# A change to a kernel

A Trainium2 kernel in raw Bass. Each change is traced through the code before it is run; then its result is given, and at the end why.

## The inputs

The reference program's inputs, by name, type and shape:

~~~text
x: float32 [16, 128, 128]
cond_8: float32 [16, 8]
L0_cond_W_base: float32 [128, 128]
L0_cond_b_base: float32 [128]
L0_cond_As: float32 [8, 16, 128]
L0_cond_Bs: float32 [8, 128, 16]
L0_attn_Wq: float32 [128, 128]
L0_attn_Wk: float32 [128, 128]
L0_attn_Wv: float32 [128, 128]
L0_attn_Wg: float32 [128, 128]
L0_attn_Wo: float32 [128, 128]
L0_attn_gamma: float32 [128]
L0_attn_beta: float32 [128]
L0_cond2_W_up: float32 [8, 256, 128]
L0_cond2_b_up: float32 [8, 256]
L0_cond2_W_gate: float32 [8, 256, 128]
L0_cond2_b_gate: float32 [8, 256]
L0_cond2_W_down: float32 [8, 128, 256]
L0_cond2_b_down: float32 [8, 128]
L0_ffn_router_w: float32 [8, 128]
L0_ffn_w1: float32 [8, 512, 128]
L0_ffn_b1: float32 [8, 512]
L0_ffn_w2: float32 [8, 128, 512]
L0_ffn_b2: float32 [8, 128]
~~~

## The kernel

This version passes the check below. Parts that the changes do not touch are left out, as marked.

~~~python
from contextlib import ExitStack
import numpy as np
import concourse.bass as bass
from concourse import mybir
F32 = mybir.dt.float32
BF16 = mybir.dt.bfloat16
I32 = mybir.dt.int32
U32 = mybir.dt.uint32
ALU = mybir.AluOpType
ACT = mybir.ActivationFunctionType
AX_X = mybir.AxisListType.X
P = 128
NB = 16
E = 8
NH = 16
GB = 4
NG = NB // GB
GT = GB * P
NT = NB * P
H2 = 256
FF = 512
FC = FF // P
TOPK = 2
LN_EPS = 1e-5
LORA_SCALE = 2.0
ROW = P + 2
REGION = NT + P
DUMMY = E * REGION
JOBS = (NT * TOPK + E * (P - 1)) // P
RING = 3
NOWHERE = 1 << 20
BUG, BDO, B2O, NBIAS = 0, E * 2 * H2, E * (2 * H2 + P), E * (2 * H2 + 2 * P)
C_BEFORE = P + E * 32
C_RANKS = C_BEFORE + P
C_ROUTER = C_RANKS + 2 * E
C_COLS = C_ROUTER + E
C_BIAS = C_COLS + 3
SMALL = C_BIAS + NBIAS // P
assert JOBS % RING == 0
def adaln_attn_ffn_kernel(nc, xT, w_first, w_rest, w_upgate, w_down, w_1, w_2, small, cond_row, cond_T,
                          dest, job_no, out):
    v_rows = nc.dram_tensor("v_rows", [NG, P, GT], F32).ap()
    bias_rows = nc.dram_tensor("bias_rows", [3, NBIAS], BF16).ap()
    routed = nc.dram_tensor("routed", [DUMMY + P, ROW], F32).ap()
    mixed = nc.dram_tensor("mixed", [TOPK * NT, P], F32).ap()
    with ExitStack() as ctx:
        def sb(name, shape, dt=F32):
            return ctx.enter_context(nc.sbuf_tensor(name, shape, dt))
        def sem(name):
            return ctx.enter_context(nc.semaphore(name))
        x_sb = sb("x_sb", [P, NT])
        wf = sb("wf", [P, 2 * P])
        wr = sb("wr", [P, 6 * P])
        wug = sb("wug", [P, E * 2 * H2])
        wd = sb("wd", [P, E * 2 * P])
        w1j = sb("w1j", [P, RING, FF + FC])
        w2 = sb("w2", [P, E * FC * P])
        crow_w = sb("crow_w", [1, NB, E])
        ccol = sb("ccol", [P, NB])
# ... lines 60 to 62 left out
        brow = sb("brow", [P, NBIAS], BF16)
        small_sb = sb("small_sb", [P, SMALL])
        ident = small_sb[:, 0:P]
        sel = small_sb[:, P:P + E * 32].rearrange("p (e c) -> p e c", e=E)
        bef_f = small_sb[:, C_BEFORE:C_BEFORE + P]
        rk = small_sb[:, C_RANKS:C_RANKS + 2 * E].rearrange("p (a e) -> p a e", a=2)
        wrt = small_sb[:, C_ROUTER:C_ROUTER + E]
        cols = small_sb[:, C_COLS:C_COLS + 3]
        b_in = small_sb[:, C_BIAS:SMALL]
        bef = sb("bef", [P, P], BF16)
        ones = sb("ones", [P, P], BF16)
        dst = sb("dst", [P, NB, TOPK], U32)
# ... lines 75 to 80 left out
        prod = sb("prod", [P, E, GT])
# ... lines 82 to 89 left out
        x1T = sb("x1T", [P, GT])
        cmax = sb("cmax", [1, NB])
        ceq = sb("ceq", [1, NB, E])
        crk = sb("crk", [1, NB])
        cexp = sb("cexp", [1, NB], I32)
        silu_sb = sb("silu_sb", [P, 2, H2])
        hid = sb("hid", [P, 2, H2])
        hidT = sb("hidT", [P, 2, H2])
        c_sb = sb("c_sb", [P, GT])
        cT = sb("cT", [P, GT])
        rows = sb("rows", [P, GB, TOPK, ROW])
        x1 = sb("x1", [P, NB, P])
        lg = sb("lg", [P, GB, E])
        lg2 = sb("lg2", [P, GB, E])
# ... lines 104 to 111 left out
        wdiff = sb("wdiff", [P, GB])
        M = sb("M", [P, GB, E], BF16)
        Mpre = sb("Mpre", [P, GB + 1, E], BF16)
        slot_f = sb("slot_f", [P, TOPK, GB])
        slot = sb("slot", [P, TOPK, GB], U32)
        cnt = sb("cnt", [1, E])
        ctiles = sb("ctiles", [1, E])
        cmp16 = sb("cmp16", [1, E, NB])
# ... lines 120 to 127 left out
        jwex = sb("jwex", [1, JOBS], I32)
# ... lines 129 to 131 left out
        late = state[:, :, :, :].rearrange("p g e t -> p (g e t)")
# ... lines 133 to 148 left out
        bank = [ctx.enter_context(nc.psum_tensor(f"bank{i}", [P, GT], F32)) for i in range(8)]
        B_XC, B_HK, B_A, B_Q, B_Y = bank[0:5]
        B_ROW, B_W = bank[5:7], bank[7]
        J_H, J_X, J_O = bank[0:3], bank[3], bank[4:7]
        names = """s_x0 s_x s_wf s_wr s_cond s_small s_crow s_late s_ugd s_w2 s_bias_out s_bias_rows s_pad s_padrow s_vst s_scatter s_out
            ones_ready brow_zero before_ready bias_split expert_ready ccol_ready
            pe_h pe_xc pe_v pe_k pe_g pe_q pe_y pe_yt pe_zt pe_o
            act_hs act_xc act_v act_k act_a act_y act_sd act_zn
# ... lines 157 to 161 left out
        S = {n: sem(n) for n in names}
        s_vload = [sem(f"s_vload{e}") for e in range(E)]
        s_job = [sem(f"s_job{r}") for r in range(RING)]
        s_put_idx = [sem(f"s_put_idx{r}") for r in range(RING)]
        s_put_res = [sem(f"s_put_res{r}") for r in range(RING)]
        s_put = [sem(f"s_put{r}") for r in range(RING)]
        s_w1j = [sem(f"s_w1j{r}") for r in range(RING)]
        s_y = [sem(f"s_y{g}") for g in range(NG)]
        block = ctx.enter_context(nc.Block())
        def grp(g):
            return bass.ds(g * GT, GT)
        def pad_experts(eng, half):
            eng.wait_ge(S["pads_ready"], 1)
            with eng.Fori(half * (E // 2), (half + 1) * (E // 2)) as e:
                r = eng.value_load(padr[0:1, bass.ds(e, 1)], min_val=0, max_val=DUMMY - P)
                eng.dma_start(routed[bass.ds(r, P), :], pad[:, :]).then_inc(S["s_padrow"], 16)
        def load_results(eng, k, y):
            for r in range(RING):
# ... lines 180 to 184 left out
        def _(sp):
            sp.dma_start(wf[:, :], w_first).then_inc(S["s_wf"], 16)
            sp.dma_start(x_sb[:, 0:GT], xT[:, 0:GT]).then_inc(S["s_x0"], 16)
            sp.dma_start(wr[:, :], w_rest).then_inc(S["s_wr"], 16)
            sp.dma_start(x_sb[:, GT:NT], xT[:, GT:NT]).then_inc(S["s_x"], 16)
            sp.dma_start(wug[:, :], w_upgate).then_inc(S["s_ugd"], 16)
            sp.dma_start(wd[:, :], w_down).then_inc(S["s_ugd"], 16)
            def spread_v(g, used):
                sp.wait_ge(S["act_v"], g + 1)
                sp.dma_start(v_rows[bass.ds(g, 1), :, :].rearrange("g p t -> p (g t)"), v_sb[:, :]).then_inc(S["s_vst"], 16)
                sp.wait_ge(S["s_vst"], g * 16 + 16)
                for e in range(E):
                    if used is not None:
                        sp.wait_ge(S["prod_ready"], used * E + e + 1)
                    src = v_rows[bass.ds(g, 1), :, :].rearrange("g (h e) t -> (g h) e t", e=E)[:, e, :]
                    sp.dma_start(state[:, bass.ds(g % 2, 1), e, :].rearrange("p g t -> p (g t)"),
                                 src.unsqueeze(1).broadcast_to([NH, E, GT])).then_inc(s_vload[e], 16)
            spread_v(0, None)
            spread_v(1, None)
            sp.dma_start(w2[:, :], w_2).then_inc(S["s_w2"], 16)
            def rows_sent(n):
                sp.wait_ge(S["s_scatter"], n * (16 * GB * TOPK))
                sp.sem_inc(S["rows_free"], 1)
            spread_v(2, 0)
            with sp.Fori(1, NG - 2) as g:
                spread_v(g + 2, g)
                rows_sent(g)
            rows_sent(NG - 2)
            rows_sent(NG - 1)
            sp.wait_ge(S["s_pad"], 3)
            sp.dma_start(routed[DUMMY:DUMMY + P, :], pad[:, :]).then_inc(S["s_padrow"], 16)
            pad_experts(sp, 0)
            def load_weights(j, r, used):
                e = sp.value_load(jwex[0:1, bass.ds(j, 1)], min_val=0, max_val=E - 1)
                if used is not None:
                    sp.wait_ge(S["gelu_done"], used)
                sp.dma_start(w1j[:, r, :], w_1[bass.ds(e, 1), :, :].rearrange("e p f -> p (e f)")).then_inc(s_w1j[r], 16)
            def load_rows(j, r, free):
                row = sp.value_load(jrow[0:1, bass.ds(j, 1)], min_val=0, max_val=DUMMY)
                if free is not None:
                    sp.wait_ge(S["jin_free"], free)
                sp.dma_start(jin[:, r, :], routed[bass.ds(row, P), :]).then_inc(s_job[r], 16)
            sp.wait_ge(S["jobs_ready"], 1)
            for r in range(RING):
                load_weights(r, r, None)
            sp.wait_ge(S["s_padrow"], 16 * (E + 1))
            sp.wait_ge(S["s_scatter"], 16 * NB * TOPK)
            for r in range(RING):
                load_rows(r, r, None)
            with sp.Fori(0, JOBS // RING - 1) as t:
# ... lines 235 to 244 left out
        def _(pool):
# ... lines 246 to 252 left out
            def key_value(g):
                half = g % 2 if isinstance(g, int) else pool.snap(g % 2)
                pool.wait_ge(S["act_k"], g + 1)
                for e in range(E):
                    pool.wait_ge(s_vload[e], g * 16 + 16)
                    st = state[:, bass.ds(half, 1), e, :].rearrange("p g t -> p (g t)")
                    pool.tensor_tensor(st, st, k_sb[:, grp(g)], ALU.mult).then_inc(S["kv_ready"], 1)
            def scatter(groups):
                pool.wait_ge(S["brow_zero"], 1)
                pool.wait_ge(S["slot_ready"], groups)
                pool.wait_ge(S["rows_ready"], groups)
                for i in range(GB):
                    for k in range(TOPK):
                        pool.indirect_dma_start(
                            out=routed, out_offset=bass.IndirectOffsetOnAxis(ap=slot[:, k, i:i + 1], axis=0),
                            in_=rows[:, i, k, :], in_offset=None,
                            bounds_check=DUMMY - 1, oob_is_err=False).then_inc(S["s_scatter"], 16)
            pool.wait_ge(S["s_bias_out"], 16)
            pool.wait_ge(S["brow_zero"], 1)
            pool.dma_start(brow[0:3, :], bias_rows).then_inc(S["s_bias_rows"], 16)
            for g in range(3):
                key_value(g)
            with pool.Fori(1, NG - 2) as g:
                key_value(g + 2)
                scatter(g)
            for n in range(NG - 2, NG + 1):
                scatter(n)
            with pool.Fori(1, JOBS // RING + 1) as n:
                for r in range(RING):
                    pool.wait_ge(S["brow_zero"], 1)
# ... lines 283 to 289 left out
        def _(act):
# ... lines 291 to 321 left out
            def root(g):
                act.wait_ge(S["var_ready"], g + 1)
                act.activation(sd[:, :], var[:, :], ACT.Sqrt).then_inc(S["act_sd"], 1)
            def take_z(g):
                act.wait_ge(S["pe_zt"], g + 1)
                act.activation(zn[:, :], B_Y[:, :], ACT.Identity, bias=cols[:, 2:3], scale=cols[:, 1:2]).then_inc(S["act_zn"], 1)
            def silu(g, n):
                act.wait_ge(S["pe_ug"], g * GB + n + 1)
                act.activation(silu_sb[:, n % 2, :], B_ROW[n % 2][:, 0:H2], ACT.Silu).then_inc(S["silu_done"], 1)
            def take_hidT(g, n):
                act.wait_ge(S["pe_ht"], g * GB + n + 1)
                act.activation(hidT[:, n % 2, :], B_ROW[n % 2][:, 0:H2], ACT.Copy).then_inc(S["hidT_ready"], 1)
            def take_c(g, n):
                act.wait_ge(S["pe_c"], g * GB + n + 1)
                act.activation(c_sb[:, n * P:(n + 1) * P], B_ROW[n % 2][:, 0:P], ACT.Copy).then_inc(S["c_ready"], 1)
            def take_cT(g):
                act.wait_ge(S["pe_ct"], g + 1)
                act.activation(cT[:, :], B_W[:, :], ACT.Copy).then_inc(S["cT_ready"], 1)
            def take_x1(g):
                act.wait_ge(S["pe_x1"], g + 1)
                act.activation(x1[:, bass.ds(g * GB, GB), :].rearrange("p b d -> p (b d)"),
                               B_Y[:, :], ACT.Copy).then_inc(S["x1_copied"], 1)
            def row_values(g):
                act.wait_ge(S["c_ready"], g * GB + GB)
                act.wait_ge(S["rows_free"], g + 1)
                for k in range(TOPK):
                    act.activation(rows[:, :, k, 0:P], c_sb[:, :].rearrange("p (b d) -> p b d", d=P), ACT.Copy)
            def row_weights(g):
                act.wait_ge(S["wdiff_ready"], g + 1)
                for k in range(TOPK):
                    last = act.activation(rows[:, :, k, P + 1:ROW].rearrange("p b o -> p (b o)"), wdiff[:, :],
                                          ACT.Sigmoid, scale=1.0 if k == 1 else -1.0)
                last.then_inc(S["rows_ready"], 1)
            def step(g, first, recurs, ahead):
                if recurs:
                    gate(g + 1)
# ... lines 358 to 387 left out
            act.sem_inc(S["rows_free"], 1)
# ... lines 389 to 396 left out
            with act.Fori(1, NG - 2) as g:
                step(g, False, True, True)
            step(NG - 2, False, True, False)
            step(NG - 1, False, False, False)
            for n in range(2, GB):
                take_hidT(NG - 1, n)
            for n in range(2, GB):
                take_c(NG - 1, n)
            take_cT(NG - 1)
            row_values(NG - 1)
            row_weights(NG - 1)
            act.wait_ge(S["s_pad"], 3)
            pad_experts(act, 1)
            def gelu(j, r, used):
                act.wait_ge(S["pe_jh"], j + 1)
                if used is not None:
                    act.wait_ge(S["pe_jo"], used)
                for c in range(FC):
                    last = act.activation(actT[:, r, c * P:(c + 1) * P], J_H[r][:, c * P:(c + 1) * P], ACT.Gelu,
                                          bias=w1j[:, r, FF + c:FF + c + 1])
                last.then_inc(S["gelu_done"], 1)
            for r in range(RING):
                gelu(r, r, None)
            with act.Fori(1, JOBS // RING) as t:
                for r in range(RING):
# ... lines 422 to 424 left out
        def _(dve):
            def chain(name, base):
                done = [base]
                def link(ins):
                    done[0] = done[0] + 1
                    ins.then_inc(S[name], 1)
                    dve.wait_ge(S[name], done[0])
                return link
# ... lines 433 to 459 left out
                    dve.tensor_tensor(prod[:, e, :], st, B_Q[:, :], ALU.mult).then_inc(S["prod_ready"], 1)
# ... lines 461 to 466 left out
            def units(g, lo, hi):
                for e in range(lo, hi):
                    if e < E:
                        unit(g, False, e)
                    unit(g, True, e - 1)
            NORM_LINKS, ROUTE_LINKS = 2, 17
# ... lines 473 to 484 left out
            def norm_apply(g, link):
# ... lines 486 to 490 left out
                last.then_inc(S["z_ready"], 1)
            def residual(g):
                dve.wait_ge(S["pe_o"], g + 1)
                dve.tensor_tensor(x1T[:, :], x_sb[:, grp(g)], B_Y[:, :], ALU.add).then_inc(S["x1_ready"], 1)
            def hidden(g, n):
                dve.wait_ge(S["silu_done"], g * GB + n + 1)
                dve.tensor_tensor(hid[:, n % 2, :], silu_sb[:, n % 2, :], B_ROW[n % 2][:, H2:2 * H2],
                                  ALU.mult).then_inc(S["hid_ready"], 1)
            def spread(ap):
                return ap.unsqueeze(2).broadcast_to([P, GB, E])
            def route(g, link):
                dve.wait_ge(S["pe_l"], g + 1)
                dve.tensor_copy(lg[:, :, :].rearrange("p b e -> p (b e)"), B_W[:, 0:GB * E]).then_inc(S["lg_copied"], 1)
                dve.wait_ge(S["lg_copied"], g + 1)
                for scores, most, onehot in ((lg, m1, oh1), (lg2, m2, oh2)):
                    link(dve.reduce_max(most[:, :], scores[:, :, :], AX_X))
                    link(dve.tensor_tensor(eq[:, :, :], scores[:, :, :], spread(most[:, :]), ALU.is_equal))
                    link(dve.tensor_tensor(eq[:, :, :], eq[:, :, :], rk[:, 0:1, :].broadcast_to([P, GB, E]), ALU.mult))
                    link(dve.reduce_max(rr[:, :], eq[:, :, :], AX_X))
                    link(dve.tensor_tensor(onehot[:, :, :], rk[:, 0:1, :].broadcast_to([P, GB, E]), spread(rr[:, :]), ALU.is_equal))
                    if scores is lg:
                        link(dve.scalar_tensor_tensor(lg2[:, :, :].rearrange("p b e -> p (b e)"),
                                                      oh1[:, :, :].rearrange("p b e -> p (b e)"), -3.0e38,
                                                      lg[:, :, :].rearrange("p b e -> p (b e)"), ALU.mult, ALU.add))
            def choose(g, link):
                dve.tensor_tensor(wdiff[:, :], m2[:, :], m1[:, :], ALU.subtract).then_inc(S["wdiff_ready"], 1)
                dve.tensor_tensor(M[:, :, :], oh1[:, :, :], oh2[:, :, :], ALU.add)
                link(dve.tensor_copy(Mpre[:, 0, :], Mpre[:, GB, :]))
                for i in range(GB):
                    ins = dve.tensor_tensor(Mpre[:, i + 1, :], Mpre[:, i, :], M[:, i, :], ALU.add)
                    if i < GB - 1:
                        link(ins)
                    else:
                        ins.then_inc(S["chosen"], 1)
            def place(g, link):
                dve.wait_ge(S["pe_rank"], g + 1)
                dve.tensor_tensor(rank[:, :, :], B_W[:, 0:GB * E].rearrange("p (b e) -> p b e", e=E),
                                  rk[:, 1:2, :].broadcast_to([P, GB, E]), ALU.add).then_inc(S["placed"], 1)
                dve.wait_ge(S["placed"], g + 1)
                dve.tensor_tensor(pick[:, 0, :, :], rank[:, :, :], oh1[:, :, :], ALU.mult)
                link(dve.tensor_tensor(pick[:, 1, :, :], rank[:, :, :], oh2[:, :, :], ALU.mult))
                link(dve.reduce_sum(slot_f[:, :, :], pick[:, :, :, :], AX_X))
                dve.wait_ge(S["rows_free"], g + 1)
                dve.tensor_copy(rows[:, :, :, P:P + 1].bitcast(U32).rearrange("p b k o -> p b (k o)"),
                                dst[:, bass.ds(g * GB, GB), :])
                dve.tensor_copy(slot[:, :, :], slot_f[:, :, :]).then_inc(S["slot_ready"], 1)
            def step(g, first, recurs):
                norm_link = chain("norm_chain", g * NORM_LINKS)
                route_link = chain("route_chain", (g - 1) * ROUTE_LINKS)
# ... lines 540 to 556 left out
                    choose(g - 1, route_link)
                hidden(g, 1)
                if recurs:
                    units(g + 1, 5, 7)
                if not first:
                    place(g - 1, route_link)
                if recurs:
                    units(g + 1, 7, E + 1)
            start_states(0)
            units(0, 1, E + 1)
            dve.wait_ge(S["s_late"], 32)
            step(0, True, True)
            with dve.Fori(1, NG - 1) as g:
                step(g, False, True)
            step(NG - 1, False, False)
            route_link = chain("route_chain", (NG - 1) * ROUTE_LINKS)
            hidden(NG - 1, 2)
            hidden(NG - 1, 3)
            route(NG - 1, route_link)
            choose(NG - 1, route_link)
            place(NG - 1, route_link)
            dve.wait_ge(S["pe_cnt"], 1)
            link(dve.tensor_copy(cnt[:, :], B_W[0:1, 0:E]))
            link(dve.tensor_tensor(padf[:, :], cnt[:, :], rk[0:1, 1, :], ALU.add))
# ... lines 581 to 596 left out
            dve.tensor_scalar(jwex[:, :], jex[:, :], float(E - 1), None, ALU.min).then_inc(S["jobs_ready"], 1)
# ... lines 598 to 630 left out
        def _(pe):
            def w(k):
                return wr[:, k * P:(k + 1) * P]
# ... lines 634 to 641 left out
            def project_vk(g, which):
                if which == 0:
                    pe.wait_ge(S["act_xc"], g + 1)
                    pe.matmul(B_XC[:, :], w(1), xc[:, :], start=True, stop=True).then_inc(S["pe_v"], 1)
                else:
                    pe.matmul(B_HK[:, :], w(2), xc[:, :], start=True, stop=True).then_inc(S["pe_k"], 1)
            def gate_q(g):
                pe.wait_ge(S["prod_ready"], g * E)
                pe.matmul(B_A[:, :], w(3), xc[:, :], start=True, stop=True).then_inc(S["pe_g"], 1)
                pe.matmul(B_Q[:, :], w(4), xc[:, :], start=True, stop=True).then_inc(S["pe_q"], 1)
            def reduce_y(g, first):
                if not first:
                    pe.wait_ge(S["x1_copied"], g)
                for r in range(2):
                    pe.wait_ge(S["prod_ready"], g * E + 4 * (r + 1))
                    for j in range(4):
                        e = 4 * r + j
                        last = pe.matmul(B_Y[32 * j:32 * j + 32, :], sel[:, e, :], prod[:, e, :],
                                         start=(r == 0), stop=(r == 1))
                last.then_inc(S["pe_y"], 1)
            def up_gate(g, n):
                if n >= 2:
                    pe.wait_ge(S["c_ready"], g * GB + n - 1)
                e = pe.value_load(cexp[0:1, bass.ds(g * GB + n, 1)], min_val=0, max_val=E - 1)
                pe.matmul(B_ROW[n % 2][:, :], x1T[:, n * P:(n + 1) * P], wug[:, bass.ds(e * (2 * H2), 2 * H2)],
                          start=True, stop=False)
                pe.matmul(B_ROW[n % 2][:, :], ones[:, :], brow[:, bass.ds(e * (2 * H2) + BUG, 2 * H2)],
                          start=False, stop=True).then_inc(S["pe_ug"], 1)
                return e
            def hidden_T(g, n):
                pe.wait_ge(S["hid_ready"], g * GB + n + 1)
                for c in range(2):
                    last = pe.transpose(B_ROW[n % 2][:, c * P:(c + 1) * P], hid[:, n % 2, c * P:(c + 1) * P], ident)
                last.then_inc(S["pe_ht"], 1)
            def down(g, n, e):
                pe.wait_ge(S["hidT_ready"], g * GB + n + 1)
                for c in range(2):
                    pe.matmul(B_ROW[n % 2][:, 0:P], hidT[:, n % 2, c * P:(c + 1) * P],
                              wd[:, bass.ds(e * (2 * P) + c * P, P)], start=(c == 0), stop=False)
                pe.matmul(B_ROW[n % 2][:, 0:P], ones[:, :], brow[:, bass.ds(e * P + BDO, P)],
                          start=False, stop=True).then_inc(S["pe_c"], 1)
            def c_T(g):
                for n in range(GB):
                    pe.wait_ge(S["c_ready"], g * GB + n + 1)
                    last = pe.transpose(B_W[:, n * P:(n + 1) * P], c_sb[:, n * P:(n + 1) * P], ident)
                last.then_inc(S["pe_ct"], 1)
            def logits(g):
                pe.wait_ge(S["cT_ready"], g + 1)
                for n in range(GB):
                    last = pe.matmul(B_W[:, n * E:(n + 1) * E], cT[:, n * P:(n + 1) * P], wrt[:, :],
                                     start=(n == 0), stop=(n == GB - 1), skip_group_check=True)
                last.then_inc(S["pe_l"], 1)
            def x1_rows(g):
                for n in range(GB):
                    last = pe.transpose(B_Y[:, n * P:(n + 1) * P], x1T[:, n * P:(n + 1) * P], ident)
                last.then_inc(S["pe_x1"], 1)
            def ranks_of(g):
                pe.wait_ge(S["lg_copied"], g + 1)
                pe.wait_ge(S["chosen"], g + 1)
                pe.matmul(B_W[:, 0:GB * E], bef[:, :], M[:, :, :].rearrange("p b e -> p (b e)"), start=True, stop=False)
                pe.matmul(B_W[:, 0:GB * E], ones[:, :], Mpre[:, 0:GB, :].rearrange("p b e -> p (b e)"),
                          start=False, stop=True).then_inc(S["pe_rank"], 1)
# ... lines 704 to 713 left out
            def mix_heads(g):
                pe.wait_ge(S["act_zn"], g + 1)
                pe.matmul(B_Y[:, :], w(5), zn[:, :], start=True, stop=True).then_inc(S["pe_o"], 1)
            def step(g, first, recurs, ahead, late):
                if recurs:
                    gate_q(g + 1)
                reduce_y(g, first)
                if not first:
                    hidden_T(g - 1, 2)
                    hidden_T(g - 1, 3)
# ... lines 724 to 738 left out
                mix_heads(g)
                if ahead:
                    project_vk(g + 2, 1)
                pe.wait_ge(S["x1_ready"], g + 1)
                reg = [up_gate(g, n) for n in range(2)]
                x1_rows(g)
                if not first:
                    ranks_of(g - 1)
                for n in range(2):
                    hidden_T(g, n)
                for n in range(2):
                    down(g, n, reg[n])
                for n in range(2, GB):
                    up_gate(g, n)
            pe.wait_ge(S["s_wf"], 16)
            pe.wait_ge(S["s_x0"], 16)
            project_h(0)
            pe.wait_ge(S["s_wr"], 16)
# ... lines 757 to 763 left out
            project_vk(1, 0)
            project_vk(1, 1)
            pe.wait_ge(S["s_small"], 16)
            pe.wait_ge(S["s_ugd"], 16 * 2)
            pe.wait_ge(S["s_bias_rows"], 16)
            pe.wait_ge(S["expert_ready"], 1)
            pe.wait_ge(S["ones_ready"], 1)
            pe.wait_ge(S["before_ready"], 1)
            def late_experts(g):
                return {n: pe.value_load(cexp[0:1, bass.ds(g * GB + n, 1)], min_val=0, max_val=E - 1) for n in (2, 3)}
            step(0, True, True, True, None)
            with pe.Fori(1, NG - 2) as g:
                step(g, False, True, True, late_experts(g - 1))
            step(NG - 2, False, True, False, late_experts(NG - 3))
            step(NG - 1, False, False, False, late_experts(NG - 2))
            late = late_experts(NG - 1)
            for n in range(2, GB):
                hidden_T(NG - 1, n)
            for n in range(2, GB):
                down(NG - 1, n, late[n])
            c_T(NG - 1)
            logits(NG - 1)
            ranks_of(NG - 1)
            pe.wait_ge(S["placed"], NG)
            pe.matmul(B_W[:, 0:E], ones[:, :], Mpre[:, GB, :], start=True, stop=True).then_inc(S["pe_cnt"], 1)
            def job_in(j, r, n):
                pe.wait_ge(s_job[r], n * 16 + 16)
# ... lines 791 to 837 left out
def kernel(x, cond_8, L0_cond_W_base, L0_cond_b_base, L0_cond_As, L0_cond_Bs, L0_attn_Wq, L0_attn_Wk, L0_attn_Wv,
# ... lines 839 to 846 left out
    arrays = {
# ... lines 848 to 850 left out
                                  a(L0_attn_Wg).T, a(L0_attn_Wq).T, a(L0_attn_Wo).T[yrow]], axis=1),
        "w_upgate": np.concatenate([a(L0_cond2_W_up), a(L0_cond2_W_gate)], axis=1).transpose(2, 0, 1).reshape(P, -1),
        "w_down": a(L0_cond2_W_down).reshape(E, P, 2, P).transpose(3, 0, 2, 1).reshape(P, -1),
        "w_1": np.concatenate([a(L0_ffn_w1).transpose(0, 2, 1), a(L0_ffn_b1).reshape(E, FC, P).transpose(0, 2, 1)], axis=2),
        "w_2": a(L0_ffn_w2).reshape(E, P, FC, P).transpose(3, 0, 2, 1).reshape(P, -1),
        "cond_row": a(cond_8).reshape(1, -1),
        "cond_T": a(cond_8).T,
# ... lines 858 to 861 left out
    ranks = np.tile(np.concatenate([E - np.arange(E), REGION * np.arange(E)]).astype(np.float32), (P, 1))
    columns = np.stack([a(L0_cond_b_base), a(L0_attn_gamma)[yrow], a(L0_attn_beta)[yrow]], axis=1)
    biases = np.concatenate([np.concatenate([a(L0_cond2_b_up), a(L0_cond2_b_gate)], axis=1).reshape(-1),
                             a(L0_cond2_b_down).reshape(-1),
                             a(L0_ffn_b2).reshape(-1)]).reshape(P, -1)
    arrays["small"] = np.concatenate([np.eye(P, dtype=np.float32), select.reshape(P, -1),
                                      np.triu(np.ones((P, P), np.float32), 1), ranks, a(L0_ffn_router_w).T,
                                      columns, biases], axis=1)
    row = np.arange(NB)
    arrays["dest"] = (GB * at[:, None, None] + (row // GB * GT + row % GB)[None, :, None]
                      + NT * np.arange(TOPK)[None, None, :]).astype(np.uint32).reshape(P, -1)
# ... lines 873 to 875 left out
    aps = {k: nc.dram_tensor(k, list(v.shape), mybir.dt.from_np(v.dtype), kind="ExternalInput").ap()
           for k, v in arrays.items()}
    out = nc.dram_tensor("out", [NB, P, P], F32, kind="ExternalOutput").ap()
# ... lines 879 to 882 left out
~~~

## The check

Each version is built for the chip and then run in the instruction-level simulator with its race detector on. The run must end, and the outputs must be finite and agree with the reference within bounds. A version can fail by a data race, a semaphore race, a deadlock, NaN or inf, wrong values, a read of memory that it has not written, or a refusal by the build. The simulator fills memory that was never written with NaN and refuses most reads of bytes that still belong to an earlier tile.

## Change 1, to the kernel above

~~~diff
--- before.py
+++ after.py
@@ -34,7 +34,8 @@
 C_RANKS = C_BEFORE + P
 C_ROUTER = C_RANKS + 2 * E
 C_COLS = C_ROUTER + E
-C_BIAS = C_COLS + 3
+C_B1 = C_COLS + 3
+C_BIAS = C_B1 + E * FC
 SMALL = C_BIAS + NBIAS // P
 assert JOBS % RING == 0
 def adaln_attn_ffn_kernel(nc, xT, w_first, w_rest, w_upgate, w_down, w_1, w_2, small, cond_row, cond_T,
@@ -53,7 +54,7 @@
         wr = sb("wr", [P, 6 * P])
         wug = sb("wug", [P, E * 2 * H2])
         wd = sb("wd", [P, E * 2 * P])
-        w1j = sb("w1j", [P, RING, FF + FC])
+        w1j = sb("w1j", [P, RING, FF])
         w2 = sb("w2", [P, E * FC * P])
         crow_w = sb("crow_w", [1, NB, E])
         ccol = sb("ccol", [P, NB])
@@ -68,6 +69,7 @@
         rk = small_sb[:, C_RANKS:C_RANKS + 2 * E].rearrange("p (a e) -> p a e", a=2)
         wrt = small_sb[:, C_ROUTER:C_ROUTER + E]
         cols = small_sb[:, C_COLS:C_COLS + 3]
+        b1 = small_sb[:, C_B1:C_B1 + E * FC]
         b_in = small_sb[:, C_BIAS:SMALL]
         bef = sb("bef", [P, P], BF16)
         ones = sb("ones", [P, P], BF16)
@@ -92,12 +94,12 @@
         ceq = sb("ceq", [1, NB, E])
         crk = sb("crk", [1, NB])
         cexp = sb("cexp", [1, NB], I32)
-        silu_sb = sb("silu_sb", [P, 2, H2])
-        hid = sb("hid", [P, 2, H2])
-        hidT = sb("hidT", [P, 2, H2])
+        silu_sb = sb("silu_sb", [P, GB, H2])
+        hid = sb("hid", [P, GB, H2])
+        hidT = sb("hidT", [P, GB, H2])
         c_sb = sb("c_sb", [P, GT])
         cT = sb("cT", [P, GT])
-        rows = sb("rows", [P, GB, TOPK, ROW])
+        rows = sb("rows", [P, 2, GB, TOPK, ROW])
         x1 = sb("x1", [P, NB, P])
         lg = sb("lg", [P, GB, E])
         lg2 = sb("lg2", [P, GB, E])
@@ -113,7 +115,7 @@
         M = sb("M", [P, GB, E], BF16)
         Mpre = sb("Mpre", [P, GB + 1, E], BF16)
         slot_f = sb("slot_f", [P, TOPK, GB])
-        slot = sb("slot", [P, TOPK, GB], U32)
+        slot = sb("slot", [P, 2, TOPK, GB], U32)
         cnt = sb("cnt", [1, E])
         ctiles = sb("ctiles", [1, E])
         cmp16 = sb("cmp16", [1, E, NB])
@@ -170,6 +172,15 @@
         block = ctx.enter_context(nc.Block())
         def grp(g):
             return bass.ds(g * GT, GT)
+        def row_place(n, last):
+            return ((B_ROW + [B_A, B_Q])[n], n) if last else (B_ROW[n % 2], n % 2)
+        def side(g):
+            return (NG - 1 - g) % 2 if isinstance(g, int) and g >= NG - 3 else 1
+        def rows_sent_before(eng, g):
+            if not isinstance(g, int):
+                eng.wait_ge(S["rows_free"], g + 1)
+            elif g >= NG - 2:
+                eng.wait_ge(S["rows_free"], g)
         def pad_experts(eng, half):
             eng.wait_ge(S["pads_ready"], 1)
             with eng.Fori(half * (E // 2), (half + 1) * (E // 2)) as e:
@@ -187,8 +198,6 @@
             sp.dma_start(x_sb[:, 0:GT], xT[:, 0:GT]).then_inc(S["s_x0"], 16)
             sp.dma_start(wr[:, :], w_rest).then_inc(S["s_wr"], 16)
             sp.dma_start(x_sb[:, GT:NT], xT[:, GT:NT]).then_inc(S["s_x"], 16)
-            sp.dma_start(wug[:, :], w_upgate).then_inc(S["s_ugd"], 16)
-            sp.dma_start(wd[:, :], w_down).then_inc(S["s_ugd"], 16)
             def spread_v(g, used):
                 sp.wait_ge(S["act_v"], g + 1)
                 sp.dma_start(v_rows[bass.ds(g, 1), :, :].rearrange("g p t -> p (g t)"), v_sb[:, :]).then_inc(S["s_vst"], 16)
@@ -201,6 +210,8 @@
                                  src.unsqueeze(1).broadcast_to([NH, E, GT])).then_inc(s_vload[e], 16)
             spread_v(0, None)
             spread_v(1, None)
+            sp.dma_start(wug[:, :], w_upgate).then_inc(S["s_ugd"], 16)
+            sp.dma_start(wd[:, :], w_down).then_inc(S["s_ugd"], 16)
             sp.dma_start(w2[:, :], w_2).then_inc(S["s_w2"], 16)
             def rows_sent(n):
                 sp.wait_ge(S["s_scatter"], n * (16 * GB * TOPK))
@@ -217,7 +228,7 @@
             def load_weights(j, r, used):
                 e = sp.value_load(jwex[0:1, bass.ds(j, 1)], min_val=0, max_val=E - 1)
                 if used is not None:
-                    sp.wait_ge(S["gelu_done"], used)
+                    sp.wait_ge(S["pe_jh"], used)
                 sp.dma_start(w1j[:, r, :], w_1[bass.ds(e, 1), :, :].rearrange("e p f -> p (e f)")).then_inc(s_w1j[r], 16)
             def load_rows(j, r, free):
                 row = sp.value_load(jrow[0:1, bass.ds(j, 1)], min_val=0, max_val=DUMMY)
@@ -257,15 +268,15 @@
                     pool.wait_ge(s_vload[e], g * 16 + 16)
                     st = state[:, bass.ds(half, 1), e, :].rearrange("p g t -> p (g t)")
                     pool.tensor_tensor(st, st, k_sb[:, grp(g)], ALU.mult).then_inc(S["kv_ready"], 1)
-            def scatter(groups):
+            def scatter(groups, b):
                 pool.wait_ge(S["brow_zero"], 1)
                 pool.wait_ge(S["slot_ready"], groups)
                 pool.wait_ge(S["rows_ready"], groups)
                 for i in range(GB):
                     for k in range(TOPK):
                         pool.indirect_dma_start(
-                            out=routed, out_offset=bass.IndirectOffsetOnAxis(ap=slot[:, k, i:i + 1], axis=0),
-                            in_=rows[:, i, k, :], in_offset=None,
+                            out=routed, out_offset=bass.IndirectOffsetOnAxis(ap=slot[:, b, k, i:i + 1], axis=0),
+                            in_=rows[:, b, i, k, :], in_offset=None,
                             bounds_check=DUMMY - 1, oob_is_err=False).then_inc(S["s_scatter"], 16)
             pool.wait_ge(S["s_bias_out"], 16)
             pool.wait_ge(S["brow_zero"], 1)
@@ -274,9 +285,9 @@
                 key_value(g)
             with pool.Fori(1, NG - 2) as g:
                 key_value(g + 2)
-                scatter(g)
+                scatter(g, 1)
             for n in range(NG - 2, NG + 1):
-                scatter(n)
+                scatter(n, side(n - 1))
             with pool.Fori(1, JOBS // RING + 1) as n:
                 for r in range(RING):
                     pool.wait_ge(S["brow_zero"], 1)
@@ -325,15 +336,18 @@
             def take_z(g):
                 act.wait_ge(S["pe_zt"], g + 1)
                 act.activation(zn[:, :], B_Y[:, :], ACT.Identity, bias=cols[:, 2:3], scale=cols[:, 1:2]).then_inc(S["act_zn"], 1)
-            def silu(g, n):
+            def silu(g, n, last=False):
+                bank, r = row_place(n, last)
                 act.wait_ge(S["pe_ug"], g * GB + n + 1)
-                act.activation(silu_sb[:, n % 2, :], B_ROW[n % 2][:, 0:H2], ACT.Silu).then_inc(S["silu_done"], 1)
-            def take_hidT(g, n):
+                act.activation(silu_sb[:, r, :], bank[:, 0:H2], ACT.Silu).then_inc(S["silu_done"], 1)
+            def take_hidT(g, n, last=False):
+                bank, r = row_place(n, last)
                 act.wait_ge(S["pe_ht"], g * GB + n + 1)
-                act.activation(hidT[:, n % 2, :], B_ROW[n % 2][:, 0:H2], ACT.Copy).then_inc(S["hidT_ready"], 1)
-            def take_c(g, n):
+                act.activation(hidT[:, r, :], bank[:, 0:H2], ACT.Copy).then_inc(S["hidT_ready"], 1)
+            def take_c(g, n, last=False):
+                bank, r = row_place(n, last)
                 act.wait_ge(S["pe_c"], g * GB + n + 1)
-                act.activation(c_sb[:, n * P:(n + 1) * P], B_ROW[n % 2][:, 0:P], ACT.Copy).then_inc(S["c_ready"], 1)
+                act.activation(c_sb[:, n * P:(n + 1) * P], bank[:, 0:P], ACT.Copy).then_inc(S["c_ready"], 1)
             def take_cT(g):
                 act.wait_ge(S["pe_ct"], g + 1)
                 act.activation(cT[:, :], B_W[:, :], ACT.Copy).then_inc(S["cT_ready"], 1)
@@ -343,13 +357,13 @@
                                B_Y[:, :], ACT.Copy).then_inc(S["x1_copied"], 1)
             def row_values(g):
                 act.wait_ge(S["c_ready"], g * GB + GB)
-                act.wait_ge(S["rows_free"], g + 1)
+                rows_sent_before(act, g)
                 for k in range(TOPK):
-                    act.activation(rows[:, :, k, 0:P], c_sb[:, :].rearrange("p (b d) -> p b d", d=P), ACT.Copy)
+                    act.activation(rows[:, side(g), :, k, 0:P], c_sb[:, :].rearrange("p (b d) -> p b d", d=P), ACT.Copy)
             def row_weights(g):
                 act.wait_ge(S["wdiff_ready"], g + 1)
                 for k in range(TOPK):
-                    last = act.activation(rows[:, :, k, P + 1:ROW].rearrange("p b o -> p (b o)"), wdiff[:, :],
+                    last = act.activation(rows[:, side(g), :, k, P + 1:ROW].rearrange("p b o -> p (b o)"), wdiff[:, :],
                                           ACT.Sigmoid, scale=1.0 if k == 1 else -1.0)
                 last.then_inc(S["rows_ready"], 1)
             def step(g, first, recurs, ahead):
@@ -397,24 +411,42 @@
             with act.Fori(1, NG - 2) as g:
                 step(g, False, True, True)
             step(NG - 2, False, True, False)
-            step(NG - 1, False, False, False)
+            g = NG - 1
+            take_y(g)
             for n in range(2, GB):
-                take_hidT(NG - 1, n)
+                take_hidT(g - 1, n)
             for n in range(2, GB):
-                take_c(NG - 1, n)
-            take_cT(NG - 1)
-            row_values(NG - 1)
-            row_weights(NG - 1)
+                take_c(g - 1, n)
+            root(g)
+            take_cT(g - 1)
+            take_z(g)
+            row_values(g - 1)
+            for n in range(GB):
+                silu(g, n, True)
+                if n >= 2:
+                    take_hidT(g, n - 2, True)
+            for n in range(2, GB):
+                take_hidT(g, n, True)
+                take_c(g, n - 2, True)
+            row_weights(g - 1)
+            for n in range(2, GB):
+                take_c(g, n, True)
+            take_cT(g)
+            row_values(g)
+            row_weights(g)
+            take_x1(g)
             act.wait_ge(S["s_pad"], 3)
             pad_experts(act, 1)
             def gelu(j, r, used):
+                e = act.value_load(jwex[0:1, bass.ds(j, 1)], min_val=0, max_val=E - 1)
                 act.wait_ge(S["pe_jh"], j + 1)
                 if used is not None:
                     act.wait_ge(S["pe_jo"], used)
                 for c in range(FC):
                     last = act.activation(actT[:, r, c * P:(c + 1) * P], J_H[r][:, c * P:(c + 1) * P], ACT.Gelu,
-                                          bias=w1j[:, r, FF + c:FF + c + 1])
+                                          bias=b1[:, bass.ds(e * FC + c, 1)])
                 last.then_inc(S["gelu_done"], 1)
+            act.wait_ge(S["jobs_ready"], 1)
             for r in range(RING):
                 gelu(r, r, None)
             with act.Fori(1, JOBS // RING) as t:
@@ -492,9 +524,10 @@
             def residual(g):
                 dve.wait_ge(S["pe_o"], g + 1)
                 dve.tensor_tensor(x1T[:, :], x_sb[:, grp(g)], B_Y[:, :], ALU.add).then_inc(S["x1_ready"], 1)
-            def hidden(g, n):
+            def hidden(g, n, last=False):
+                bank, r = row_place(n, last)
                 dve.wait_ge(S["silu_done"], g * GB + n + 1)
-                dve.tensor_tensor(hid[:, n % 2, :], silu_sb[:, n % 2, :], B_ROW[n % 2][:, H2:2 * H2],
+                dve.tensor_tensor(hid[:, r, :], silu_sb[:, r, :], bank[:, H2:2 * H2],
                                   ALU.mult).then_inc(S["hid_ready"], 1)
             def spread(ap):
                 return ap.unsqueeze(2).broadcast_to([P, GB, E])
@@ -530,10 +563,10 @@
                 dve.tensor_tensor(pick[:, 0, :, :], rank[:, :, :], oh1[:, :, :], ALU.mult)
                 link(dve.tensor_tensor(pick[:, 1, :, :], rank[:, :, :], oh2[:, :, :], ALU.mult))
                 link(dve.reduce_sum(slot_f[:, :, :], pick[:, :, :, :], AX_X))
-                dve.wait_ge(S["rows_free"], g + 1)
-                dve.tensor_copy(rows[:, :, :, P:P + 1].bitcast(U32).rearrange("p b k o -> p b (k o)"),
+                rows_sent_before(dve, g)
+                dve.tensor_copy(rows[:, side(g), :, :, P:P + 1].bitcast(U32).rearrange("p b k o -> p b (k o)"),
                                 dst[:, bass.ds(g * GB, GB), :])
-                dve.tensor_copy(slot[:, :, :], slot_f[:, :, :]).then_inc(S["slot_ready"], 1)
+                dve.tensor_copy(slot[:, side(g), :, :], slot_f[:, :, :]).then_inc(S["slot_ready"], 1)
             def step(g, first, recurs):
                 norm_link = chain("norm_chain", g * NORM_LINKS)
                 route_link = chain("route_chain", (g - 1) * ROUTE_LINKS)
@@ -557,24 +590,33 @@
                     choose(g - 1, route_link)
                 hidden(g, 1)
                 if recurs:
-                    units(g + 1, 5, 7)
+                    units(g + 1, 5, E + 1)
                 if not first:
                     place(g - 1, route_link)
-                if recurs:
-                    units(g + 1, 7, E + 1)
             start_states(0)
             units(0, 1, E + 1)
             dve.wait_ge(S["s_late"], 32)
             step(0, True, True)
-            with dve.Fori(1, NG - 1) as g:
+            with dve.Fori(1, NG - 2) as g:
                 step(g, False, True)
-            step(NG - 1, False, False)
-            route_link = chain("route_chain", (NG - 1) * ROUTE_LINKS)
-            hidden(NG - 1, 2)
-            hidden(NG - 1, 3)
-            route(NG - 1, route_link)
-            choose(NG - 1, route_link)
-            place(NG - 1, route_link)
+            step(NG - 2, False, True)
+            g = NG - 1
+            norm_link = chain("norm_chain", g * NORM_LINKS)
+            route_link = chain("route_chain", (g - 1) * ROUTE_LINKS)
+            hidden(g - 1, 2)
+            hidden(g - 1, 3)
+            norm_stats(g, norm_link)
+            norm_apply(g, norm_link)
+            route(g - 1, route_link)
+            choose(g - 1, route_link)
+            residual(g)
+            place(g - 1, route_link)
+            for n in range(GB):
+                hidden(g, n, True)
+            route_link = chain("route_chain", g * ROUTE_LINKS)
+            route(g, route_link)
+            choose(g, route_link)
+            place(g, route_link)
             dve.wait_ge(S["pe_cnt"], 1)
             link(dve.tensor_copy(cnt[:, :], B_W[0:1, 0:E]))
             link(dve.tensor_tensor(padf[:, :], cnt[:, :], rk[0:1, 1, :], ALU.add))
@@ -649,36 +691,39 @@
                 pe.wait_ge(S["prod_ready"], g * E)
                 pe.matmul(B_A[:, :], w(3), xc[:, :], start=True, stop=True).then_inc(S["pe_g"], 1)
                 pe.matmul(B_Q[:, :], w(4), xc[:, :], start=True, stop=True).then_inc(S["pe_q"], 1)
-            def reduce_y(g, first):
-                if not first:
+            def reduce_y(g, r, first):
+                if r == 0 and not first:
                     pe.wait_ge(S["x1_copied"], g)
-                for r in range(2):
-                    pe.wait_ge(S["prod_ready"], g * E + 4 * (r + 1))
-                    for j in range(4):
-                        e = 4 * r + j
-                        last = pe.matmul(B_Y[32 * j:32 * j + 32, :], sel[:, e, :], prod[:, e, :],
-                                         start=(r == 0), stop=(r == 1))
-                last.then_inc(S["pe_y"], 1)
-            def up_gate(g, n):
-                if n >= 2:
+                pe.wait_ge(S["prod_ready"], g * E + 4 * (r + 1))
+                for j in range(4):
+                    e = 4 * r + j
+                    last = pe.matmul(B_Y[32 * j:32 * j + 32, :], sel[:, e, :], prod[:, e, :],
+                                     start=(r == 0), stop=(r == 1))
+                if r == 1:
+                    last.then_inc(S["pe_y"], 1)
+            def up_gate(g, n, last=False):
+                bank, r = row_place(n, last)
+                if n >= 2 and not last:
                     pe.wait_ge(S["c_ready"], g * GB + n - 1)
                 e = pe.value_load(cexp[0:1, bass.ds(g * GB + n, 1)], min_val=0, max_val=E - 1)
-                pe.matmul(B_ROW[n % 2][:, :], x1T[:, n * P:(n + 1) * P], wug[:, bass.ds(e * (2 * H2), 2 * H2)],
+                pe.matmul(bank[:, :], x1T[:, n * P:(n + 1) * P], wug[:, bass.ds(e * (2 * H2), 2 * H2)],
                           start=True, stop=False)
-                pe.matmul(B_ROW[n % 2][:, :], ones[:, :], brow[:, bass.ds(e * (2 * H2) + BUG, 2 * H2)],
+                pe.matmul(bank[:, :], ones[:, :], brow[:, bass.ds(e * (2 * H2) + BUG, 2 * H2)],
                           start=False, stop=True).then_inc(S["pe_ug"], 1)
                 return e
-            def hidden_T(g, n):
+            def hidden_T(g, n, last=False):
+                bank, r = row_place(n, last)
                 pe.wait_ge(S["hid_ready"], g * GB + n + 1)
                 for c in range(2):
-                    last = pe.transpose(B_ROW[n % 2][:, c * P:(c + 1) * P], hid[:, n % 2, c * P:(c + 1) * P], ident)
-                last.then_inc(S["pe_ht"], 1)
-            def down(g, n, e):
+                    ins = pe.transpose(bank[:, c * P:(c + 1) * P], hid[:, r, c * P:(c + 1) * P], ident)
+                ins.then_inc(S["pe_ht"], 1)
+            def down(g, n, e, last=False):
+                bank, r = row_place(n, last)
                 pe.wait_ge(S["hidT_ready"], g * GB + n + 1)
                 for c in range(2):
-                    pe.matmul(B_ROW[n % 2][:, 0:P], hidT[:, n % 2, c * P:(c + 1) * P],
+                    pe.matmul(bank[:, 0:P], hidT[:, r, c * P:(c + 1) * P],
                               wd[:, bass.ds(e * (2 * P) + c * P, P)], start=(c == 0), stop=False)
-                pe.matmul(B_ROW[n % 2][:, 0:P], ones[:, :], brow[:, bass.ds(e * P + BDO, P)],
+                pe.matmul(bank[:, 0:P], ones[:, :], brow[:, bass.ds(e * P + BDO, P)],
                           start=False, stop=True).then_inc(S["pe_c"], 1)
             def c_T(g):
                 for n in range(GB):
@@ -717,7 +762,7 @@
             def step(g, first, recurs, ahead, late):
                 if recurs:
                     gate_q(g + 1)
-                reduce_y(g, first)
+                reduce_y(g, 1, first)
                 if not first:
                     hidden_T(g - 1, 2)
                     hidden_T(g - 1, 3)
@@ -739,6 +784,9 @@
                 mix_heads(g)
                 if ahead:
                     project_vk(g + 2, 1)
+                if first:
+                    pe.wait_ge(S["s_ugd"], 16 * 2)
+                    pe.wait_ge(S["s_bias_rows"], 16)
                 pe.wait_ge(S["x1_ready"], g + 1)
                 reg = [up_gate(g, n) for n in range(2)]
                 x1_rows(g)
@@ -748,6 +796,8 @@
                     hidden_T(g, n)
                 for n in range(2):
                     down(g, n, reg[n])
+                if recurs:
+                    reduce_y(g + 1, 0, False)
                 for n in range(2, GB):
                     up_gate(g, n)
             pe.wait_ge(S["s_wf"], 16)
@@ -764,26 +814,45 @@
             project_vk(1, 0)
             project_vk(1, 1)
             pe.wait_ge(S["s_small"], 16)
-            pe.wait_ge(S["s_ugd"], 16 * 2)
-            pe.wait_ge(S["s_bias_rows"], 16)
             pe.wait_ge(S["expert_ready"], 1)
             pe.wait_ge(S["ones_ready"], 1)
             pe.wait_ge(S["before_ready"], 1)
             def late_experts(g):
                 return {n: pe.value_load(cexp[0:1, bass.ds(g * GB + n, 1)], min_val=0, max_val=E - 1) for n in (2, 3)}
+            reduce_y(0, 0, True)
             step(0, True, True, True, None)
             with pe.Fori(1, NG - 2) as g:
                 step(g, False, True, True, late_experts(g - 1))
             step(NG - 2, False, True, False, late_experts(NG - 3))
-            step(NG - 1, False, False, False, late_experts(NG - 2))
-            late = late_experts(NG - 1)
+            g = NG - 1
+            late = late_experts(g - 1)
+            reduce_y(g, 1, False)
             for n in range(2, GB):
-                hidden_T(NG - 1, n)
+                hidden_T(g - 1, n)
+            y_T(g)
             for n in range(2, GB):
-                down(NG - 1, n, late[n])
-            c_T(NG - 1)
-            logits(NG - 1)
-            ranks_of(NG - 1)
+                down(g - 1, n, late[n])
+            c_T(g - 1)
+            logits(g - 1)
+            z_T(g)
+            mix_heads(g)
+            pe.wait_ge(S["x1_ready"], g + 1)
+            reg = []
+            for n in range(GB):
+                reg.append(up_gate(g, n, True))
+                if n == 0:
+                    ranks_of(g - 1)
+                if n >= 2:
+                    hidden_T(g, n - 2, True)
+            for n in range(2, GB):
+                hidden_T(g, n, True)
+                down(g, n - 2, reg[n - 2], True)
+            for n in range(2, GB):
+                down(g, n, reg[n], True)
+            c_T(g)
+            x1_rows(g)
+            logits(g)
+            ranks_of(g)
             pe.wait_ge(S["placed"], NG)
             pe.matmul(B_W[:, 0:E], ones[:, :], Mpre[:, GB, :], start=True, stop=True).then_inc(S["pe_cnt"], 1)
             def job_in(j, r, n):
@@ -851,7 +920,7 @@
                                   a(L0_attn_Wg).T, a(L0_attn_Wq).T, a(L0_attn_Wo).T[yrow]], axis=1),
         "w_upgate": np.concatenate([a(L0_cond2_W_up), a(L0_cond2_W_gate)], axis=1).transpose(2, 0, 1).reshape(P, -1),
         "w_down": a(L0_cond2_W_down).reshape(E, P, 2, P).transpose(3, 0, 2, 1).reshape(P, -1),
-        "w_1": np.concatenate([a(L0_ffn_w1).transpose(0, 2, 1), a(L0_ffn_b1).reshape(E, FC, P).transpose(0, 2, 1)], axis=2),
+        "w_1": a(L0_ffn_w1).transpose(0, 2, 1),
         "w_2": a(L0_ffn_w2).reshape(E, P, FC, P).transpose(3, 0, 2, 1).reshape(P, -1),
         "cond_row": a(cond_8).reshape(1, -1),
         "cond_T": a(cond_8).T,
@@ -866,7 +935,7 @@
                              a(L0_ffn_b2).reshape(-1)]).reshape(P, -1)
     arrays["small"] = np.concatenate([np.eye(P, dtype=np.float32), select.reshape(P, -1),
                                       np.triu(np.ones((P, P), np.float32), 1), ranks, a(L0_ffn_router_w).T,
-                                      columns, biases], axis=1)
+                                      columns, a(L0_ffn_b1).reshape(E * FC, P).T, biases], axis=1)
     row = np.arange(NB)
     arrays["dest"] = (GB * at[:, None, None] + (row // GB * GT + row % GB)[None, :, None]
                       + NT * np.arange(TOPK)[None, None, :]).astype(np.uint32).reshape(P, -1)
~~~

### Trace

1. Hunks in order.
- Constants: C_B1, 32 columns in `small` before C_BIAS.
- `w1j` loses FC columns; `b1` view added.
- `silu_sb`, `hid`, `hidT` go to 4 slots; `rows` and `slot` gain a side.
- `row_place`, `side`, `rows_sent_before` added.
- SP: `wug`/`wd` loads move after spread_v(1); load_weights waits on pe_jh.
- Pool: scatter takes a side.
- Act: banks by row_place, unrolled last group, gelu bias from `b1`.
- DVE: units(5, E+1) before place; unrolled last group.
- PE: reduce_y split, s_ugd/s_bias_rows waits moved, last group unrolled over B_ROW, B_A, B_Q.
- Host: w_1 and small repacked.

2. Bias layout. Host columns are ident, select, before, ranks, router, columns(3), b1(32), biases(48), matching C_B1 = C_COLS+3 and C_BIAS = C_B1+32. `reshape(E*FC, P).T` puts b1[e, c*128+p] at row p, column e*4+c. gelu reads `b1[:, bass.ds(e * FC + c, 1)]`, at most 7*4+3 = 31. It is a [P,1] SBUF operand, which the Trainium skill's ScalarE page allows as a bias. `jwex` is written by the instruction that raises jobs_ready, clamped to 7, and act now waits `jobs_ready` 1 before gelu. take_z has already used `cols`, from the same load. Sound.

3. Sides, NG = 4. Group 0 is handled in the one-trip loop, and `side` gives 1 for it. Groups 1, 2, 3 are ints: (3-g)%2 gives 0, 1, 0. Pool: `scatter(g, 1)` for group 0, then n = 2, 3, 4 give side(1)=0, side(2)=1, side(3)=0. DVE and act split their loops at the same place (Fori(1, 2), then step(2)), so all three agree.

4. Reuse of a side. Group 0 uses untouched side 1. Group 1 waits for nothing and uses untouched side 0. Group 2 waits rows_free 2, raised after `rows_sent(1)` sees s_scatter 128. Group 3 waits 3, after s_scatter 256. The counts name the right earlier occupant, groups 0 and 1.

5. Can other increments meet s_scatter 128? Group 1 no longer waits for group 0's scatter, so pool may issue its eight DMAs while group 0's are in flight. On the DMA page's model, engines finish independently, so 128 could include a few group 1 increments. That is a real weakness by that page. All these increments come from one pool queue in issue order. A parallel case stands in the printed lines: spread_v(0) and spread_v(1) both raise s_vload[e] with no wait between on the earlier load, while pool waits for 16; the act_v side is partly hidden. Whether the race detector flags increments of one queue is not settled by the page; this stays open, as a possible rather than certain fault.

6. Last-group PSUM. up_gate(3,2) overwrites B_A and up_gate(3,3) B_Q. `reduce_y(g, 1, ...)` with g=3 has waited prod_ready 32, so all reads of B_Q for group 3 are done. The gate read of B_A precedes take_y(3) in ScalarE's FIFO, and the path to x1_ready passes through take_z(3). B_ROW[0], B_ROW[1] hold rows 2 and 3 of group 2 until take_c; `c_T(g - 1)` waits c_ready 9 to 12 before up_gate(3,0). Closed.

7. Job banks. J_H[2] is B_A, J_X is B_Q, J_O[0] is B_Y. c_T(3) waits c_ready 16, so A and Q are read out. take_x1(3) reads B_Y late, but gelu follows it on act; job_down consumes gelu's output, though its waits are left out.

8. B_W in the tail. c_T(3) must follow place(2)'s read of B_W. DVE runs place(2) before hidden(3,0), and c_ready 13 descends from hidden(3,0). ranks_of(2) waits lg_copied 3 and chosen 3. logits(3) waits cT_ready 4. The count matmul still waits placed 4. wdiff: row_weights(2) is earlier in act's FIFO than take_cT(3), and choose(3) descends from pe_l 4. M: ranks_of(2) precedes logits(3) on PE. c_sb: row_values(2) precedes silu(3,0) on act, from which take_c(3,0)'s pe_c 13 descends, and c_T(2) precedes on PE.

9. Slots of hid and silu. silu(3,0) rewrites slot 0 after pe_ug 13, and PE passed hidden_T(2,2), which waited for hid. hidT slot 0 was last read by down(2,2), earlier on PE. Slots 2 and 3 are new and written before read.

10. Deadlock in the tail? PE: up_gate 0, ranks_of(2), up_gate 1, up_gate 2, hidden_T 0, up_gate 3, hidden_T 1. DVE: residual(3), place(2), hidden 0 to 3. Act: silu 0, 1, 2, take_hidT 0, silu 3, take_hidT 1, then take_hidT 2, take_c 0, and so on. PE then issues hidden_T 2, down 0, hidden_T 3, down 1, down 2, down 3. Each is fed by an earlier item. row_values(2) needs only group 0's scatter; row_values(3) needs group 1's, whose rows_ready came in step(2). No cycle.

11. Split reduce_y. r=0 for g+1 waits x1_copied g+1 and prod_ready (g+1)*8+4, in step(g) before up_gate(g,2). x1_rows(g) is earlier on PE. Does act's take_x1(g) precede silu(g,2)? That order is left out, so no cycle is shown. DVE reaches those prods without up_gate(g,2) in the printed part. B_Y receives no other printed write between the r=0 and r=1 matmuls; each quadrant has its own first matmul with start, so the PSUM page's clearing stays in its quadrant. Residual's B_Y read ended at x1_ready.

12. load_weights now waits pe_jh, raised once the up matmuls have read w1j; gelu no longer reads w1j. The old wait also implied J_H[r] was free. job_up's own wait and place after job_down are left out, so nothing printed shows a conflict.

13. Moved waits: `if first` waits s_ugd 32 and s_bias_rows 16 before up_gate(0,0), the first printed use. SP's spread_v(1) needs act_v 2, fed by project_vk(1,0) before step(0), so no cycle.

14. Chain counts: route 11 + choose 4 + place 2 = 17, so bases 34 and 51 hold; norm base 6 follows three groups of two. Growth is about 10 KiB per partition; no total can be formed.

15. Weighing: sides, banks, chains and host layout agree. The riskiest new access is group 2's write to side 1, closed by `eng.wait_ge(S["rows_free"], g)`, with the shared s_scatter count of step 5 as the rival, a semaphore race. No certain fault is met, so the forecast is a pass with that reservation.

Verdict before the run: it passes the check (chance of passing: 64 in 100).

### Result

The version failed with a semaphore race.

~~~text
SemaphoreRace: Pool (I-509) increments semaphore 115:s_scatter from 128 to 144 and is not ordered after SP (I-125)'s wait for it >= 128, which can be met by Pool (I-480) (incremented it to 16), Pool (I-483) (incremented it to 32), Pool (I-486) (incremented it to 48), Pool (I-489) (incremented it to 64), Pool (I-492) (incremented it to 80), Pool (I-495) (incremented it to 96), Pool (I-498) (incremented it to 112), Pool (I-501) (incremented it to 128) and also by Pool (I-483) (incremented it to 32), Pool (I-486) (incremented it to 48), Pool (I-489) (incremented it to 64), Pool (I-492) (incremented it to 80), Pool (I-495) (incremented it to 96), Pool (I-498) (incremented it to 112), Pool (I-501) (incremented it to 128) and this update: on hardware the wait may pass after either.
~~~

## Trying a fix

Step 5 found it: SP (I-125) is `rows_sent(1)`, waiting for `s_scatter` 128; Pool (I-509) likely belongs to group 1 on side 0, Pool (I-480) to (I-501) to group 0. One semaphore per side makes each reused count ordered through `rows_free`.

~~~diff
--- before.py
+++ after.py
@@ -153,5 +153,5 @@
         B_ROW, B_W = bank[5:7], bank[7]
         J_H, J_X, J_O = bank[0:3], bank[3], bank[4:7]
-        names = """s_x0 s_x s_wf s_wr s_cond s_small s_crow s_late s_ugd s_w2 s_bias_out s_bias_rows s_pad s_padrow s_vst s_scatter s_out
+        names = """s_x0 s_x s_wf s_wr s_cond s_small s_crow s_late s_ugd s_w2 s_bias_out s_bias_rows s_pad s_padrow s_vst s_scatter0 s_scatter1 s_out
             ones_ready brow_zero before_ready bias_split expert_ready ccol_ready
             pe_h pe_xc pe_v pe_k pe_g pe_q pe_y pe_yt pe_zt pe_o
@@ -214,13 +214,13 @@
             sp.dma_start(wd[:, :], w_down).then_inc(S["s_ugd"], 16)
             sp.dma_start(w2[:, :], w_2).then_inc(S["s_w2"], 16)
-            def rows_sent(n):
-                sp.wait_ge(S["s_scatter"], n * (16 * GB * TOPK))
+            def rows_sent(b, n):
+                sp.wait_ge(S[f"s_scatter{b}"], n * (16 * GB * TOPK))
                 sp.sem_inc(S["rows_free"], 1)
             spread_v(2, 0)
             with sp.Fori(1, NG - 2) as g:
                 spread_v(g + 2, g)
-                rows_sent(g)
-            rows_sent(NG - 2)
-            rows_sent(NG - 1)
+                rows_sent(1, g)
+            rows_sent(0, 1)
+            rows_sent(1, NG - 2)
             sp.wait_ge(S["s_pad"], 3)
             sp.dma_start(routed[DUMMY:DUMMY + P, :], pad[:, :]).then_inc(S["s_padrow"], 16)
@@ -240,5 +240,6 @@
                 load_weights(r, r, None)
             sp.wait_ge(S["s_padrow"], 16 * (E + 1))
-            sp.wait_ge(S["s_scatter"], 16 * NB * TOPK)
+            sp.wait_ge(S["s_scatter0"], 2 * (16 * GB * TOPK))
+            sp.wait_ge(S["s_scatter1"], (NG - 2) * (16 * GB * TOPK))
             for r in range(RING):
                 load_rows(r, r, None)
@@ -278,5 +279,5 @@
                             out=routed, out_offset=bass.IndirectOffsetOnAxis(ap=slot[:, b, k, i:i + 1], axis=0),
                             in_=rows[:, b, i, k, :], in_offset=None,
-                            bounds_check=DUMMY - 1, oob_is_err=False).then_inc(S["s_scatter"], 16)
+                            bounds_check=DUMMY - 1, oob_is_err=False).then_inc(S[f"s_scatter{b}"], 16)
             pool.wait_ge(S["s_bias_out"], 16)
             pool.wait_ge(S["brow_zero"], 1)
~~~

Groups 0 and 2 raise `s_scatter1` to 128 and 256; groups 1 and 3 do so for `s_scatter0`. Group 2 waits for `rows_free` 2 and group 3 for 3, each raised after SP saw its side's 128. The final waits cover all 512. The patch takes one more semaphore, and a left-out use of the old name would fail. A hidden fault in the job banks, whose waits are left out, remains the larger risk. Chance of passing: 82 in 100.

The patched version passed the check.

The run confirms that counting by side leaves no race for the check to report; no chip ran the patched version. The patch cures the fault and keeps group 1's freedom to start before group 0's rows have landed. It gives up one semaphore. `rows_sent(1, NG - 2)` still raises `rows_free` to 4, which no printed wait needs. The hunks of change 1 outside this path passed together and are not proven one by one.

## Why change 1 failed

The rule is in the message, and the Trainium skill's DMA page gives its ground: a DMA must not raise a semaphore while a wait on it is still counting an earlier batch of DMAs to which it does not belong, unless something orders it after that wait or after the increments the wait counts.

The passing kernel made both writers wait `rows_free` g + 1, which is 2 for group 1 and was raised only after SP's wait, so group 1's increments came later. In the failing version `elif g >= NG - 2:` is false for g = 1, so neither writer waits.

The same pattern recurs there for the wait of 256 against group 2, and for 384 against group 3 (not run to a report).

A chip could be harmed: `rows_free` could reach 2 with a group 0 DMA unfinished, and group 2 would overwrite side 1's `rows` and `slot` under it (not run).

The trace in hindsight. Step 5 reached the fault, then left it open: "Whether the race detector flags increments of one queue is not settled". It weighed one issuing queue as comfort, although the DMA page it cites denies completion order and warns that a later DMA's increments can fill an earlier wait's count. The check names semaphore races, and step 4 had already noted that group 1 "waits for nothing"; together these decide it.

Step 4's "The counts name the right earlier occupant" is false: 128 does not name group 0 once group 1 is free to count. Step 15 then called the side reuse "closed by" `rows_free`, whose own source was the weak wait.

The `s_vload` parallel in step 5 was no evidence: it did not trace what orders that pair, and `act_v` was partly unseen there. For `s_scatter`, the removed line `act.wait_ge(S["rows_free"], g + 1)` showed the protection lost.

To carry over. When a buffer is doubled and a wait before its writer is dropped, check whether that wait also kept the next batch of DMAs from raising a semaphore on which an earlier batch is still being counted. If it did, and nothing else orders the later increments after that wait or after the increments it counts, the total no longer says which batch has landed.
